# A change to a kernel

A Trainium2 kernel in raw Bass. Each change is traced through the code before it is run; then its result is given, and at the end why.

## The inputs

From the reference program:

~~~python
kernel_name = 'mk_gnn_resnorm_d4_gnn_r32_5a6bf7'
~~~

The reference program's inputs, by name, type and shape:

~~~text
x: float32 [3125, 128]
src: int32 [100000]
dst: int32 [100000]
edge_attr_64: float32 [100000, 64]
edge_type_32: int32 [100000]
edge_type_500: int32 [100000]
L0_gnn_rel_embedding: float32 [500, 128]
L0_gnn_W_e1: float32 [128, 384]
L0_gnn_W_e2: float32 [1, 128]
L1_gnn_Wq: float32 [128, 128]
L1_gnn_bq: float32 [128]
L1_gnn_Wk: float32 [128, 128]
L1_gnn_bk: float32 [128]
L1_gnn_Wv: float32 [128, 128]
L1_gnn_bv: float32 [128]
L1_gnn_We: float32 [64, 128]
L1_gnn_Wskip: float32 [128, 128]
L1_gnn_bskip: float32 [128]
L1_gnn_g1: float32 [128]
L1_gnn_b1: float32 [128]
L1_gnn_g2: float32 [128]
L1_gnn_b2: float32 [128]
L1_gnn_Wf1: float32 [128, 512]
L1_gnn_bf1: float32 [512]
L1_gnn_Wf2: float32 [512, 128]
L1_gnn_bf2: float32 [128]
L2_gnn_W_r: float32 [32, 128, 128]
L2_gnn_Wq_w: float32 [128, 128]
L2_gnn_Wq_b: float32 [128]
L2_gnn_Wk_w: float32 [384, 128]
L2_gnn_Wk_b: float32 [128]
L2_gnn_rule_emb: float32 [100, 128]
L2_gnn_bias: float32 [128]
L2_gnn_ln_gamma: float32 [128]
L2_gnn_ln_beta: float32 [128]
L2_gnn_rule_ids: int32 [4]
L3_gnn_W1_l: float32 [128, 128]
L3_gnn_W1_r: float32 [128, 128]
L3_gnn_att1: float32 [4, 32]
L3_gnn_b1: float32 [128]
L3_gnn_W2_l: float32 [128, 128]
L3_gnn_W2_r: float32 [128, 128]
L3_gnn_att2: float32 [4, 32]
L3_gnn_b2: float32 [128]
~~~

## The kernel

This version passes the check below. Parts that the changes do not touch are left out, as marked.

~~~python
import concourse.bass as bass
from concourse import mybir
from contextlib import ExitStack, contextmanager
F32, BF16 = mybir.dt.float32, mybir.dt.bfloat16
I32, U32, U16, U8 = mybir.dt.int32, mybir.dt.uint32, mybir.dt.uint16, mybir.dt.uint8
ALU = mybir.AluOpType
ACT = mybir.ActivationFunctionType
AX = mybir.AxisListType
ENG = mybir.EngineType
P = 128
N, E, D = 3125, 100000, 128
NT = (N + P - 1) // P
NPAD = NT * P
NLAST = N - (NT - 1) * P
RELS, TYPES = 500, 32
ED = 64
ROWS = 125
ECOL = E // ROWS
PAIR = 2 * P
U = 4
C = 16
HD = 8
G = 2 * -(-((E + (PAIR - 1) * NT) // PAIR) // C)
SEQ = G * P
# ... lines 25 to 39 left out
LQ = 164
class Count:
    def __init__(self, sem):
        self.sem, self.n = sem, 0
    def inc(self, ins, k=1):
        ins.then_inc(self.sem, k)
        self.n += k
    def wait(self, eng):
        eng.wait_ge(self.sem, self.n)
    def link(self, eng, ins):
        self.inc(ins)
        self.wait(eng)
# ... lines 52 to 56 left out
    def inc(self, ins):
        ins.then_inc(self.count.sem, 1)
        self.k += 1
    def wait(self, eng):
        eng.wait_ge(self.count.sem, self.i * self.per + (self.count.n + self.k))
    def link(self, eng, ins):
        self.inc(ins)
        self.wait(eng)
# ... lines 65 to 69 left out
def bc(ap, axis, n):
    u = ap.unsqueeze(axis)
    shape = list(u.shape)
    shape[axis] = n
    return u.to_broadcast(shape)
def gnn_kernel(nc, A, out):
    ctx = ExitStack()
    with ctx:
        nc_dram = lambda name, shape, dt=F32: nc.dram_tensor("scr_" + name, shape, dt, kind="Internal")
        def sb(name, shape, dt=F32):
            return ctx.enter_context(nc.sbuf_tensor("sb_" + name, shape, dt))
# ... lines 81 to 85 left out
        class Phase:
# ... lines 87 to 90 left out
            def __call__(self, name):
                self.counts.append(Count(self.stack.enter_context(nc.semaphore(name))))
# ... lines 93 to 99 left out
                    def _(sp):
                        for c in self.counts:
                            sp.sem_clear(c.sem)
# ... lines 103 to 106 left out
        d_msg = nc_dram("tab_msg", [NPAD * TYPES, 2 * D])
# ... lines 108 to 110 left out
        X = sb("x", [P, NT, D])
        ACC = sb("acc", [P, NT, W0])
        QT = sb("qt", [P, NT * LQ])
        ident = sb("ident", [P, P])
# ... lines 115 to 117 left out
        ones = sb("ones", [P, P])
# ... lines 119 to 135 left out
        FW = sb("fw", [P, SEQ])
        TT = sb("tt", [P, SEQ])
        KEPT = sb("kept", [P, 4 * G * C])
        signs = sb("signs", [P, 7])
        flips = sb("flips", [P, 7])
        PS = ctx.enter_context(nc.psum_tensor("psum", [P, 8, 512], F32))
        def over(buf, at, shape, dt=F32, parts=P):
# ... lines 143 to 156 left out
        at = Marks()
# ... lines 158 to 202 left out
        LAF = LA[:, :, :, :].rearrange("p g c h -> p (g c h)")
# ... lines 204 to 243 left out
                def _(sp):
                    for t, name in ((dst, "dst"), (kind, "edge_type_32"), (src, "src"), (rel, "edge_type_500")):
                        s_l.inc(sp.dma_start(t, A[name].rearrange("(p c) -> p c", p=ROWS)), 16)
# ... lines 247 to 303 left out
                def _(pe):
                    pe.wait_ge(s_v.sem, at.counted)
                    add_counts(pe, s_pe, NT)
# ... lines 307 to 311 left out
                def _(pool):
                    s_p.inc(pool.iota(ENDS, [[2 * P, BOTH]], base=2 * P - 1 - NILS, channel_multiplier=0,
                                      allow_small_or_imprecise_dtypes=True))
# ... lines 315 to 325 left out
                def _(pe):
                    pe.wait_ge(s_v.sem, 2)
                    add_counts(pe, s_pe, BOTH)
# ... lines 329 to 405 left out
                def _(pool):
                    fetch_attrs(pool, attrs)
                @block.sync
                def _(sp):
                    store_attrs(sp, stores)
# ... lines 411 to 423 left out
                def _(pool):
                    s_p.inc(pool.iota(tile_no, [[1, 8]], base=0, channel_multiplier=8, allow_small_or_imprecise_dtypes=True))
                    fetch_attrs(pool, attrs)
# ... lines 427 to 454 left out
                def _(sp):
                    store_attrs(sp, stores)
                @block.scalar
                def _(act):
                    for h in range(2):
                        act.wait_ge(s_pe.sem, h + 3)
                        s_c.inc(act.activation(to[:, 0, h * 4:(h + 1) * 4, :],
                                               PS[:, 6 + h, 0:4 * Q].rearrange("p (b q) -> p b q", b=4), ACT.Copy))
# ... lines 463 to 542 left out
        def turn(tag, src, dst, wide, attrs=(0, 0), stores=(0, 0)):
# ... lines 544 to 546 left out
            s_here = [sem(f"{tag}_here{h}") for h in range(2)]
# ... lines 548 to 569 left out
                def _(pool):
                    fetch_attrs(pool, attrs)
                @block.sync
                def _(sp):
                    store_attrs(sp, stores)
# ... lines 575 to 597 left out
        both = lambda place, h: place[:, h * P:(h + 1) * P]
# ... lines 599 to 617 left out
                def _(dve):
                    s_v.link(dve, dve.tensor_scalar(keyi, KEYI.rearrange("p c g -> p g c"), 6, None, ALU.logical_shift_right))
                    s_v.inc(dve.tensor_copy(REP.rearrange("p (g c h) -> p g c h", c=C, h=HD), bc(keyi, 3, HD)))
                @block.gpsimd
                def _(pool):
                    fetch_attrs(pool, attrs)
                @block.sync
                def _(sp):
                    store_attrs(sp, stores)
        def repeated_kinds(tag, attrs, stores):
# ... lines 628 to 630 left out
            H = HD // 2
# ... lines 632 to 647 left out
                def _(pool):
                    fetch_attrs(pool, attrs)
                @block.sync
                def _(sp):
                    store_attrs(sp, stores)
        def flags(tag, kinds, attrs, stores):
# ... lines 654 to 656 left out
            up, down = (up4, down4) if kinds else (up8, down8)
# ... lines 658 to 661 left out
                def _(pe):
                    pe.matmul(PS[:, 2, 0:1], up[:, :], keys_of[:, n - 1:n], start=True, stop=True)
                    pe.matmul(PS[:, 2, 1:2], down[:, :], keys_of[:, 0:1], start=True, stop=True).then_inc(s_pe.sem, 1)
# ... lines 665 to 687 left out
                def _(pool):
                    fetch_attrs(pool, attrs)
                @block.sync
                def _(sp):
                    store_attrs(sp, stores)
# ... lines 693 to 698 left out
                def _(dve):
                    for index, w in ((src_i, 1), (prj_i, 3)):
                        s_v.inc(dve.tensor_copy(gc(index), LIST.rearrange("p c g w -> p w g c")[:, w]))
                @block.sync
                def _(sp):
                    store_attrs(sp, stores)
                    attr_kept_all(sp)
        WCAT = over(TT, 0, [512])
        BIAS = over(TT, 512, [512], F32, 1)
# ... lines 708 to 710 left out
        HID = over(LAF, 0, [NT, D])
        def project(tag, src, width, keep, adds, sends, bias=True, attrs=(0, 0), room=0, own=None):
            sem = Phase()
            s_t, s_pe, s_a, s_v = sem(tag + "_t"), sem(tag + "_pe"), sem(tag + "_a"), sem(tag + "_v")
            s_st = [sem(f"{tag}_st{j}") for j in range(5)]
            s_here, s_stored = sem(tag + "_here"), sem(tag + "_stored")
            turns, whole = NT // 5, 16 * len(sends)
            qt = QT[:, 0:NT * (keep + room)].rearrange("p (t q) -> p t q", q=keep + room)[:, :, 0:keep]
            with sem.block() as block:
# ... lines 720 to 736 left out
                def _(pool):
                    fetch_attrs(pool, attrs)
# ... lines 739 to 765 left out
                def _(sp):
                    base = sends[0][0]
                    with sp.Fori(0, turns) as i:
                        for j in range(5):
                            sp.wait_ge(s_v.sem, i * 5 + j + 6)
                            for a, b, table in sends:
                                if table is d_msg:
                                    to = table[:, :].rearrange("(t p r) o -> t p r o", p=P, r=TYPES)[bass.ds(i * 5 + j, 1), :, :, D:2 * D]
# ... lines 774 to 781 left out
        class Norms:
# ... lines 783 to 785 left out
            def norm(self, dve, x, scratch, gamma=None, beta=None):
                v, mean, var = self.s_v, self.mean, self.var
# ... lines 788 to 800 left out
            def roots(self, act):
                for n in self.asked:
                    act.wait_ge(self.s_v.sem, n)
                    act.activation(self.var, self.var, ACT.Sqrt).then_inc(self.s_a.sem, 1)
        row_of = lambda name: A[name].rearrange("(a n) -> a n", a=1)
        rows_of = lambda name: row_of(name).to_broadcast([P, D])
# ... lines 807 to 832 left out
        def tiles_of(eng, which, table, at, n=C, top=NT - 1):
# ... lines 834 to 837 left out
        def scores(tag, kind, table, width, qw):
# ... lines 839 to 843 left out
            s_spill, s_stored = [sem(f"{tag}_spill{k}") for k in range(T)], sem(tag + "_stored")
            s_oh, s_ohT, s_ohc, s_q = (sem(tag + x) for x in ("_oh", "_ohT", "_ohc", "_q"))
            s_v, s_at, s_atc, s_e = sem(tag + "_v"), sem(tag + "_at"), sem(tag + "_atc"), sem(tag + "_e")
            qt = QT[:, 0:NT * qw].rearrange("p (t q) -> p t q", q=qw)
# ... lines 848 to 851 left out
            def turned(b):
                return PS[:, b, 0:U * P // 2].bitcast(BF16).rearrange("p (a d) -> p a d", d=P)
# ... lines 854 to 1038 left out
        def softmax(tag, flag, whole, H, divide, scale=1.0, own=False):
            sem = Phase()
            s_v, s_pe, s_a = sem(tag + "_v"), sem(tag + "_pe"), sem(tag + "_a")
            stages = []
# ... lines 1043 to 1113 left out
                def _(act):
                    act.wait_ge(s_v.sem, at.shifted)
                    act.activation(XS, XS, ACT.Exp, scale=-scale if own else scale).then_inc(s_a.sem, 1)
# ... lines 1117 to 1121 left out
        def aggregate(tag, heads, add, eps=0.0):
# ... lines 1123 to 1134 left out
            M = G // 2
# ... lines 1136 to 1139 left out
            def ready(m, k, e):
                return m * per + (start + (k - 1) * (2 + U) + 1 + e)
            with sem.block() as block:
                @block.vector
                def _(dve):
# ... lines 1145 to 1187 left out
                    to = ACC[:, :, 0:D]
# ... lines 1189 to 1207 left out
                def _(pe):
                    pe.sem_inc(s_sum.sem, T)
                    with pe.Fori(0, M) as m:
                        for k in range(T):
                            pe.wait_ge(s_v.sem, ready(m, k, 1))
# ... lines 1213 to 1219 left out
                def _(act):
                    with act.Fori(0, M) as m:
                        for k in range(T):
                            act.wait_ge(s_sum.sem, m * T + (k - 1 + T))
                            for e in range(2):
# ... lines 1225 to 1229 left out
                                act.activation(hot(nth), places(OHBS, k)[:, e, :, :], ACT.Copy).then_inc(s_oh.sem, 1)
# ... lines 1231 to 1235 left out
                def _(sp):
# ... lines 1237 to 1242 left out
                    with sp.Fori(0, M - 1) as m:
                        for k in range(T):
                            sp.wait_ge(s_v.sem, ready(m, k, 1))
                            sp.sem_inc(s_gate.sem, 1)
                            sp.wait_ge(s_oh.sem, m * (2 * T) + (2 * k + 2))
                            sp.sem_inc(s_gate.sem, 1)
                            load(m + 1, k)
        QT0 = QT[:, 0:NT * (D + 1)].rearrange("p (t q) -> p t q", q=D + 1)
        RELS = over(FW, 5200, [4, W0], F32, ROWS)
        ALPHAS = over(TT, 2400, [NT, P])
        def layer0_tables(attrs, more):
# ... lines 1254 to 1259 left out
            sem = Phase()
            s_l, s_v, s_pe = sem("l0w_l"), sem("l0w_v"), sem("l0w_pe")
            with sem.block() as block:
                @block.sync
                def _(sp):
                    s_l.inc(sp.dma_start(W1, A["L0_gnn_W_e1"].rearrange("d (a f) -> d a f", a=3)), 16)
                    s_l.inc(sp.dma_start(w2, A["L0_gnn_W_e2"].rearrange("a d -> d a")), 16)
                    s_l.inc(sp.dma_start(REL, A["L0_gnn_rel_embedding"].rearrange("(t p) d -> p t d", p=ROWS)), 16)
                @block.gpsimd
                def _(pool):
                    fetch_attrs(pool, attrs)
# ... lines 1271 to 1284 left out
                def _(dve):
                    s_v.inc(dve.memset(BIAS, 0.0))
                    s_v.inc(dve.memset(WCAT, 0.0))
                    s_v.wait(dve)
# ... lines 1289 to 1300 left out
        def source_rows(attrs, stores):
            each = over(XT, 0, [NT, P])
            flat = lambda t: t.rearrange("p t n -> p (t n)")
            sem = Phase()
            s_v, s_pe, s_a = sem("l0r_v"), sem("l0r_pe"), sem("l0r_a")
# ... lines 1306 to 1308 left out
                def _(dve):
                    s_v.inc(dve.tensor_tensor(each, bc(ident[:, :], 1, NT), bc(QT0[:, :, D], 2, P), ALU.mult))
                @block.tensor
                def _(pe):
                    pe.wait_ge(s_v.sem, 1)
                    for b in range(-(-whole // 512)):
                        a, z = b * 512, min(whole, b * 512 + 512)
                        s_pe.inc(pe.matmul(PS[:, b, 0:z - a], ones[:, :], flat(each)[:, a:z], start=True, stop=True))
                @block.gpsimd
                def _(pool):
                    fetch_attrs(pool, attrs)
                @block.sync
                def _(sp):
                    store_attrs(sp, stores)
                @block.scalar
                def _(act):
                    for b in range(-(-whole // 512)):
                        a, z = b * 512, min(whole, b * 512 + 512)
                        act.wait_ge(s_pe.sem, b + 1)
                        s_a.inc(act.activation(flat(ALPHAS)[:, a:z], PS[:, b, 0:z - a], ACT.Copy))
        def layer0_edges(tag):
# ... lines 1330 to 1336 left out
            sem = Phase()
            s_done, s_v, s_oh, s_t, s_tc, s_rel, s_hot, s_sum = (sem(tag + x) for x in
# ... lines 1339 to 1347 left out
            turned = lambda k: PS[:, 4 + k % 2, 0:256].bitcast(BF16)
            with sem.block() as block:
                @block.gpsimd
                def _(pool):
                    def rows(i):
                        for k in range(T):
                            pool.wait_ge(s_done.sem, i * T + k + 1)
                            pool.sem_inc(s_gate.sem, 1)
                            gather(pool, I1[:, k, :], d_dst[:, :], RA[:, k, :, :], s_land[k])
                    pool.sem_inc(attr_kept[SLOTS].sem, 16)
                    with pool.Fori(0, HOSTED) as i:
# ... lines 1359 to 1363 left out
                        pool.sem_inc(attr_gate.sem, 1)
# ... lines 1365 to 1368 left out
                def _(sp):
                    with sp.Fori(0, HOSTED) as i:
                        sp.wait_ge(attr_here[SLOTS].sem, i * (16 * U) + 16 * U)
                        sp.dma_start(d_attr[bass.ds(i, 1), :, C - U:C, :].rearrange("g p c d -> (g p) c d"),
                                     ATTRS[:, SLOTS, :, :]).then_inc(attr_kept[SLOTS].sem, 16)
                @block.vector
                def _(dve):
                    def rel_one_hots(k, at):
                        one_hot(dve, ONE[:, k, :, :], rdl, at).then_inc(s_oh.sem, 1)
                    def add(t, tiles):
                        for j in range(U):
                            acc = ACC[:, bass.ds(tiles[j], 1), :]
                            t.link(dve, dve.tensor_tensor(acc, acc, sums[:, j:j + 1, 0:W0], ALU.add))
# ... lines 1382 to 1388 left out
                    dve.sem_inc(s_v.sem, per)
# ... lines 1390 to 1414 left out
                def _(pe):
                    def turn_one_hots(k):
                        for j in range(U):
                            m = pe.transpose(turned(k)[:, j * P:(j + 1) * P], ONE[:, k, j, :], ident16[:, :])
                        m.then_inc(s_t.sem, 1)
# ... lines 1420 to 1432 left out
                    pe.wait_ge(s_tc.sem, 1)
# ... lines 1434 to 1436 left out
                    with pe.Fori(0, EG) as i:
                        parts = tiles_of(pe, ENG.PE, rbt, i * C + U, C, 3)
                        for k in range(T):
                            pe.wait_ge(s_oh.sem, i * T + k + 3)
                            turn_one_hots((k + 2) % T)
                            pe.wait_ge(s_tc.sem, i * T + k + 2)
# ... lines 1443 to 1448 left out
                def _(act):
                    def copy_one_hots(k):
                        act.activation(ONET[:, k, :, :].rearrange("p a d -> p (a d)"), turned(k), ACT.Copy)\
                           .then_inc(s_tc.sem, 1)
# ... lines 1453 to 1456 left out
                    for k in range(2):
                        act.wait_ge(s_t.sem, k + 1)
                        copy_one_hots(k)
                    s_made.inc(distances(0, 0))
                    with act.Fori(0, EG) as i:
                        t = Step(s_made, i, T * made)
                        for k in range(T):
# ... lines 1464 to 1467 left out
                            for j in range(U):
                                ins = act.activation(HOT[:, k, j, :], HOT[:, k, j, :], ACT.Relu, scale=less[:, j:j + 1],
                                                     bias=weight[:, j:j + 1])
                            ins.then_inc(s_hot.sem, 1)
                            act.wait_ge(s_t.sem, i * T + k + 3)
# ... lines 1473 to 1477 left out
        def layer0_nodes(attrs, stores):
            sem = Phase()
            s_v, s_a = sem("l0f_v"), sem("l0f_a")
            norms = Norms(s_v, s_a)
            S, Z = over(TT, 4200, [NT]), over(TT, 4232, [NT])
            own = over(FW, 0, [NT, D])
            with sem.block() as block:
                @block.vector
                def _(dve):
# ... lines 1487 to 1490 left out
                    v.wait(dve)
# ... lines 1492 to 1494 left out
                    v.link(dve, dve.tensor_tensor(own, own, bc(Z, 2, D), ALU.mult))
                    v.link(dve, dve.tensor_tensor(X[:, :, :], X[:, :, :], own, ALU.add))
                    norms.norm(dve, X[:, :, :], own)
                @block.gpsimd
                def _(pool):
                    fetch_attrs(pool, attrs)
                @block.sync
                def _(sp):
                    store_attrs(sp, stores)
                @block.scalar
                def _(act):
                    norms.roots(act)
        def layer1_tables(attrs):
            sem = Phase()
            s_l, s_v = sem("l1w_l"), sem("l1w_v")
            names = ("q", "k", "v", "skip")
            with sem.block() as block:
                @block.sync
                def _(sp):
                    for n, w in enumerate(names):
                        s_l.inc(sp.dma_start(WCAT[:, n * D:(n + 1) * D], A["L1_gnn_W" + w][:, :]), 16)
                        s_l.inc(sp.dma_start(BIAS[:, n * D:(n + 1) * D], row_of("L1_gnn_b" + w)), 16)
                    s_l.wait(sp)
                @block.vector
                def _(dve):
                    dve.wait_ge(s_l.sem, 128)
                    s_v.inc(dve.tensor_scalar(WCAT[:, 0:D], WCAT[:, 0:D], 0.25, None, ALU.mult))
                    s_v.inc(dve.tensor_scalar(BIAS[:, 0:D], BIAS[:, 0:D], 0.25, None, ALU.mult))
            project("l1p", X, 4 * D, D, (3 * D, 4 * D), [(D, 3 * D, d_kv)], attrs=attrs)
        def layer1():
            sem = Phase()
            s_l = sem("l1e_l")
            with sem.block() as block:
                @block.sync
                def _(sp):
                    s_l.inc(sp.dma_start(WE, A["L1_gnn_We"][:, :]), 16)
                    s_l.wait(sp)
            scores("l1s", "mha", d_kv, 2 * D, D)
            turn("l1ta", from_columns(LAF, True), to_columns(XT, True), True)
# ... lines 1534 to 1632 stand in the diff
            WQ = over(FW, 256, [D])
            WQT = over(FW, 384, [D])
            KM = over(FW, 512, [TYPES + 4])
            HREL = over(FW, 576, [TYPES])
            HRUL = over(FW, 640, [4])
            BQ = over(FW, 656, [1])
# ... lines 1639 to 1658 stand in the diff
                    pool.indirect_dma_start(out=RULE, out_offset=None, in_=A["L2_gnn_rule_emb"][:, :],
                                            in_offset=bass.IndirectOffsetOnAxis(ap=RID, axis=0)).then_inc(s_r.sem, 16)
                    s_r.n += 16
                    s_r.wait(pool)
# ... lines 1663 to 1771 stand in the diff
            turn("l2tb", from_columns(XT, False), to_halves, False)
            ROW2 = over(FW, 3200, [3, D])
            sem = Phase()
            s_l, s_v = sem("l2m_l"), sem("l2m_v")
            with sem.block() as block:
                @block.vector
                def _(dve):
                    al = ALPHA.rearrange("p (g c) -> p g c", c=C)
                    s_v.link(dve, dve.tensor_reduce(al, LA4, AX.X, ALU.add))
                    s_v.inc(dve.tensor_scalar(al, al, 0.25, None, ALU.mult))
            aggregate("l2g", 0, False)
            sem = Phase()
            s_l, s_v, s_a = sem("l2f_l"), sem("l2f_v"), sem("l2f_a")
            norms = Norms(s_v, s_a)
            H = ACC[:, :, 0:D]
            with sem.block() as block:
                @block.sync
                def _(sp):
                    for n, w in enumerate(("bias", "ln_gamma", "ln_beta")):
                        s_l.inc(sp.dma_start(ROW2[:, n, :], rows_of("L2_gnn_" + w)), 16)
                @block.vector
                def _(dve):
                    dve.wait_ge(s_l.sem, 48)
                    s_v.link(dve, dve.tensor_tensor(H, H, bc(ROW2[:, 0, :], 1, NT), ALU.add))
                    norms.norm(dve, H, over(FW, 0, [NT, D]), ROW2[:, 1, :], ROW2[:, 2, :])
                    s_v.link(dve, dve.tensor_scalar(H, H, 0.0, None, ALU.max))
                    s_v.link(dve, dve.tensor_tensor(X[:, :, :], X[:, :, :], H, ALU.add))
                    norms.norm(dve, X[:, :, :], over(FW, 0, [NT, D]))
                @block.scalar
                def _(act):
                    norms.roots(act)
        def gatv2(n, src, final):
            tag = f"l3{n}"
            sem = Phase()
            s_l = sem(tag + "w_l")
            with sem.block() as block:
                @block.sync
                def _(sp):
                    s_l.inc(sp.dma_start(WCAT[:, 0:D], A[f"L3_gnn_W{n}_r"][:, :]), 16)
# ... lines 1811 to 1813 left out
                    s_l.wait(sp)
            project(tag + "p", src, 2 * D, D, None, [(D, 2 * D, d_xl)], bias=False, room=4, own=(D, 2 * D))
            sem = Phase()
            s_v = sem(tag + "o_v")
            qt = QT[:, 0:NT * (D + 4)].rearrange("p (t q) -> p t q", q=D + 4)
# ... lines 1819 to 1832 left out
            sem = Phase()
            s_l, s_v, s_a = sem(tag + "f_l"), sem(tag + "f_v"), sem(tag + "f_a")
            norms = Norms(s_v, s_a)
            H = ACC[:, :, 0:D]
            with sem.block() as block:
                @block.sync
                def _(sp):
                    s_l.inc(sp.dma_start(ROW1, rows_of(f"L3_gnn_b{n}")), 16)
                    s_l.wait(sp)
                    if final:
# ... lines 1843 to 1845 left out
                        s_l.wait(sp)
# ... lines 1847 to 1859 left out
                def _(act):
                    norms.roots(act)
# ... lines 1862 to 1899 left out
~~~

## The check

Each version is built for the chip and then run in the instruction-level simulator with its race detector on. The run must end, and the outputs must be finite and agree with the reference within bounds. A version can fail by a data race, a semaphore race, a deadlock, NaN or inf, wrong values, a read of memory that it has not written, or a refusal by the build. The simulator fills memory that was never written with NaN and refuses most reads of bytes that still belong to an earlier tile.

## Change 1, to the kernel above

~~~diff
--- before.py
+++ after.py
@@ -1534,99 +1534,6 @@
             softmax("l1x", cD, whole_d, HD, False)
             turn("l1tb", from_columns(XT, True), to_columns(LAF, True), True)
             aggregate("l1g", HD, True)
-            RWS = over(FW, 3200, [4, D])
-            WF1 = over(FW, 3712, [4 * D])
-            WF2 = over(FW, 4224, [4, D])
-            BF1 = over(FW, 4736, [4])
-            BF2 = over(TT, 4300, [D], F32, 1)
-            H = ACC[:, :, 0:D]
-            sem = Phase()
-            s_l, s_v, s_a = sem("l1f_l"), sem("l1f_v"), sem("l1f_a")
-            norms = Norms(s_v, s_a)
-            with sem.block() as block:
-                @block.sync
-                def _(sp):
-                    for n, w in enumerate(("g1", "b1", "g2", "b2")):
-                        s_l.inc(sp.dma_start(RWS[:, n, :], rows_of("L1_gnn_" + w)), 16)
-                    s_l.inc(sp.dma_start(WF1, A["L1_gnn_Wf1"][:, :]), 16)
-                    s_l.inc(sp.dma_start(WF2, A["L1_gnn_Wf2"].rearrange("(c p) d -> p c d", p=P)), 16)
-                    s_l.inc(sp.dma_start(BF1, A["L1_gnn_bf1"].rearrange("(c p) -> p c", p=P),
-                                         allow_slow_non_contiguous=True), 16)
-                    s_l.inc(sp.dma_start(BF2, row_of("L1_gnn_bf2")), 16)
-                    s_l.wait(sp)
-                @block.vector
-                def _(dve):
-                    dve.wait_ge(s_l.sem, 128)
-                    norms.norm(dve, H, over(FW, 0, [NT, D]), RWS[:, 0, :], RWS[:, 1, :])
-                @block.scalar
-                def _(act):
-                    norms.roots(act)
-            hin, hT = over(TT, 0, [5, P]), over(TT, 640, [5, P])
-            gT = over(TT, 1280, [5, 4, P])
-            sem = Phase()
-            s_t, s_tc, s_up, s_g, s_dn, s_add = (sem("ffn" + x) for x in ("_t", "_tc", "_up", "_g", "_dn", "_add"))
-            s_here = sem("ffn_here")
-            with sem.block() as block:
-                @block.gpsimd
-                def _(pool):
-                    pool.sem_inc(s_t.sem, 1)
-                    with pool.Fori(0, NT // 5) as i:
-                        pool.wait_ge(s_t.sem, i * 5 + 1)
-                        pool.tensor_copy(hin, H[:, bass.ds(i * 5, 5), :]).then_inc(s_here.sem, 1)
-                @block.tensor
-                def _(pe):
-                    def up(i, j):
-                        pe.transpose(PS[:, 0, 0:P], hin[:, j, :], ident[:, :]).then_inc(s_t.sem, 1)
-                        pe.wait_ge(s_tc.sem, i * 5 + j + 1)
-                        for c in range(4):
-                            m = pe.matmul(PS[:, 1 + j, c * P:(c + 1) * P], WF1[:, c * P:(c + 1) * P], hT[:, j, :],
-                                          start=True, stop=True)
-                        m.then_inc(s_up.sem, 1)
-                    pe.sem_inc(s_add.sem, 1)
-                    with pe.Fori(0, NT // 5) as i:
-                        pe.wait_ge(s_here.sem, i + 1)
-                        up(i, 0)
-                        for j in range(5):
-                            if j < 4:
-                                up(i, j + 1)
-                            pe.wait_ge(s_g.sem, (i * 5 + j) * 4 + 4)
-                            pe.wait_ge(s_add.sem, i * 5 + j + 1)
-                            for c in range(4):
-                                pe.matmul(PS[:, 6, 0:D], gT[:, j, c, :], WF2[:, c, :], start=c == 0, stop=False)
-                            pe.matmul(PS[:, 6, 0:D], ones[0:1, :], BF2, start=False, stop=True).then_inc(s_dn.sem, 1)
-                @block.scalar
-                def _(act):
-                    with act.Fori(0, NT // 5) as i:
-                        for j in range(5):
-                            act.wait_ge(s_up.sem, i * 5 + j + 1)
-                            for c in range(4):
-                                act.activation(gT[:, j, c, :], PS[:, 1 + j, c * P:(c + 1) * P], ACT.Gelu, bias=BF1[:, c:c + 1])\
-                                   .then_inc(s_g.sem, 1)
-                @block.vector
-                def _(dve):
-                    def turned(i, j):
-                        dve.wait_ge(s_t.sem, i * 5 + j + 2)
-                        dve.tensor_copy(hT[:, j, :], PS[:, 0, 0:P]).then_inc(s_tc.sem, 1)
-                    with dve.Fori(0, NT // 5) as i:
-                        turned(i, 0)
-                        for j in range(5):
-                            if j < 4:
-                                turned(i, j + 1)
-                            dve.wait_ge(s_dn.sem, i * 5 + j + 1)
-                            at = bass.ds(i * 5 + j, 1)
-                            dve.tensor_tensor(HID[:, at, :], H[:, at, :], PS[:, 6:7, 0:D], ALU.add).then_inc(s_add.sem, 1)
-            sem = Phase()
-            s_v, s_a = sem("l1n_v"), sem("l1n_a")
-            norms = Norms(s_v, s_a)
-            with sem.block() as block:
-                @block.vector
-                def _(dve):
-                    norms.norm(dve, HID, over(FW, 0, [NT, D]), RWS[:, 2, :], RWS[:, 3, :])
-                    s_v.link(dve, dve.tensor_tensor(X[:, :, :], X[:, :, :], HID, ALU.add))
-                    norms.norm(dve, X[:, :, :], over(FW, 0, [NT, D]))
-                @block.scalar
-                def _(act):
-                    norms.roots(act)
         def layer2():
             WR = over(XT, 0, [TYPES, D])
             WK2, WK3 = over(FW, 0, [D]), over(FW, 128, [D])
@@ -1639,20 +1546,58 @@
             RID = over(FW, 660, [1], U32, 4)
             RULE = over(FW, 700, [D], F32, 4)
             M = TYPES + 4
-            sem = Phase()
-            s_l, s_v, s_pe, s_id = sem("l2w_l"), sem("l2w_v"), sem("l2w_pe"), sem("l2w_id")
+            RWS = over(KEPT, 0, [4, D])
+            WF1 = over(KEPT, 512, [4 * D])
+            WF2 = over(KEPT, 1024, [4, D])
+            BF1 = over(KEPT, 1536, [4])
+            BF2 = over(KEPT, 1600, [D], F32, 1)
+            H = ACC[:, :, 0:D]
+            FIRST = 3
+            scratch = over(TT, 1024, [FIRST, D])
+            xT, hT = over(TT, 1408, [P]), over(TT, 1536, [P])
+            gT = over(TT, 1664, [4, P])
+            mean, var = over(TT, 2200, [FIRST]), over(TT, 2204, [FIRST])
+            stages = [over(FW, 1024, [4, 512]), over(FW, 1024 + 2048, [4, 512])]
+            KEY = over(FW, 5500, [D])
+            qt = QT[:, 0:NT * LQ].rearrange("p (t q) -> p t q", q=LQ)
+            WRF = WR.rearrange("p r o -> p (r o)")
+            target = d_msg[:, :].rearrange("(t p r) o -> t p r o", p=P, r=TYPES)
+            sem = Phase()
+            s_l, s_w, s_id, s_v, s_a = sem("l2w_l"), sem("l2w_w"), sem("l2w_id"), sem("l2w_v"), sem("l2w_a")
             s_r, = sem.rows_moved(1)
-            with sem.block() as block:
-                @block.sync
-                def _(sp):
+            s_t, s_xt, s_up, s_g, s_dn, s_add = (sem("ffn" + x) for x in ("_t", "_xt", "_up", "_g", "_dn", "_add"))
+            s_prep, s_prepc = sem("l2w_prep"), sem("l2w_prepc")
+            s_pe, s_c, s_key = sem("pr_pe"), [sem(f"pr_c{h}") for h in range(2)], sem("pr_key")
+            s_st, s_kept, s_sent = [sem(f"pr_st{h}") for h in range(2)], sem("pr_kept"), sem("pr_sent")
+            ready, entered, rooted, roots = {}, {}, {}, []
+            turned, moved_in = {}, {}
+            def bank(n):
+                return PS[:, n % 2 + 2 * (n // 2 % 2), :]
+            with sem.block() as block:
+                @block.sync
+                def _(sp):
+                    for n, w in enumerate(("g1", "b1", "g2", "b2")):
+                        s_l.inc(sp.dma_start(RWS[:, n, :], rows_of("L1_gnn_" + w)), 16)
+                    s_l.inc(sp.dma_start(WF1, A["L1_gnn_Wf1"][:, :]), 16)
+                    s_l.inc(sp.dma_start(WF2, A["L1_gnn_Wf2"].rearrange("(c p) d -> p c d", p=P)), 16)
+                    s_l.inc(sp.dma_start(BF1, A["L1_gnn_bf1"].rearrange("(c p) -> p c", p=P),
+                                         allow_slow_non_contiguous=True), 16)
+                    s_l.inc(sp.dma_start(BF2, row_of("L1_gnn_bf2")), 16)
                     s_id.inc(sp.dma_start(RID.bitcast(I32), A["L2_gnn_rule_ids"].rearrange("(p a) -> p a", a=1)), 16)
                     wk = A["L2_gnn_Wk_w"].rearrange("(a f) d -> a f d", a=3)
                     for t, src in ((WR, A["L2_gnn_W_r"].rearrange("r f o -> f r o")), (WQ, A["L2_gnn_Wq_w"][:, :]),
                                    (WCAT[:, 0:D], A["L2_gnn_Wq_w"][:, :]), (WCAT[:, LQ:LQ + D], wk[0]), (WK2, wk[1]), (WK3, wk[2]),
                                    (BIAS[:, 0:D], row_of("L2_gnn_Wq_b")), (BIAS[:, LQ:LQ + D], row_of("L2_gnn_Wk_b")),
                                    (BQ, A["L2_gnn_Wq_b"].rearrange("(p a) -> p a", a=1))):
-                        s_l.inc(sp.dma_start(t, src), 16)
-                    s_l.wait(sp)
+                        s_w.inc(sp.dma_start(t, src), 16)
+                    for i in range(NT):
+                        for m in range(2):
+                            for h in range(2):
+                                sp.wait_ge(s_c[h].sem, i * 4 + 2 * m + 2)
+                            sp.dma_start(target[i, :, m * 16:(m + 1) * 16, 0:D],
+                                         stages[m].rearrange("p a (r o) -> p (a r) o", o=D)).then_inc(s_st[m].sem, 16)
+                    for s in (s_st[0], s_st[1], s_sent):
+                        sp.wait_ge(s.sem, NT * 16)
                 @block.gpsimd
                 def _(pool):
                     pool.wait_ge(s_id.sem, 16)
@@ -1663,109 +1608,198 @@
                 @block.vector
                 def _(dve):
                     v = s_v
-                    dve.wait_ge(s_l.sem, 9 * 16)
-                    v.link(dve, dve.tensor_reduce(HREL, WR, AX.X, ALU.add))
-                    v.link(dve, dve.tensor_scalar(HREL, HREL, 1.0 / D, None, ALU.mult))
-                    dve.wait_ge(s_pe.sem, 1)
-                    v.inc(dve.tensor_copy(HRUL, PS[:, 0, 0:4]))
-                    v.inc(dve.tensor_copy(WQT, PS[:, 1, 0:D]))
-                    dve.wait_ge(s_pe.sem, 2)
-                    v.inc(dve.tensor_copy(KM[:, 0:TYPES], PS[:, 2, 0:TYPES]))
-                    v.inc(dve.tensor_copy(KM[:, TYPES:M], PS[:, 2, TYPES:M]))
-                    dve.wait_ge(s_pe.sem, 3)
-                    v.inc(dve.tensor_copy(WCAT[:, D:LQ], PS[:, 3, 0:M]))
-                    v.inc(dve.tensor_copy(BIAS[:, D:LQ], PS[0:1, 4, 0:M]))
+                    def norm(x, name, gamma=None, beta=None):
+                        n = x.shape[1]
+                        mu, va = mean[:, 0:n], var[:, 0:n]
+                        v.link(dve, dve.tensor_reduce(mu, x, AX.X, ALU.add))
+                        v.link(dve, dve.tensor_scalar(mu, mu, 1.0 / D, None, ALU.mult))
+                        v.link(dve, dve.tensor_tensor(x, x, bc(mu, 2, D), ALU.subtract))
+                        v.link(dve, dve.tensor_tensor(scratch[:, 0:n, :], x, x, ALU.mult))
+                        v.link(dve, dve.tensor_reduce(va, scratch[:, 0:n, :], AX.X, ALU.add))
+                        v.link(dve, dve.tensor_scalar(va, va, 1.0 / D, 1e-5, ALU.mult, ALU.add))
+                        roots.append(name)
+                        rooted[name] = (v.n, va)
+                        dve.wait_ge(s_a.sem, len(roots))
+                        v.link(dve, dve.reciprocal(va, va))
+                        v.link(dve, dve.tensor_tensor(x, x, bc(va, 2, D), ALU.mult))
+                        if gamma is not None:
+                            v.link(dve, dve.tensor_tensor(x, x, bc(gamma, 1, n), ALU.mult))
+                            v.link(dve, dve.tensor_tensor(x, x, bc(beta, 1, n), ALU.add))
+                    def enter(a, b):
+                        norm(H[:, a:b, :], ("in", a), RWS[:, 0, :], RWS[:, 1, :])
+                        for f in range(a, b):
+                            entered[f] = v.n
+                    def leave(a, b):
+                        dve.wait_ge(s_add.sem, b)
+                        hid, x = HID[:, a:b, :], X[:, a:b, :]
+                        norm(hid, ("hid", a), RWS[:, 2, :], RWS[:, 3, :])
+                        v.link(dve, dve.tensor_tensor(x, x, hid, ALU.add))
+                        norm(x, ("out", a))
+                        for f in range(a, b):
+                            ready[f] = v.n
+                    def add(f):
+                        dve.wait_ge(s_dn.sem, f + 1)
+                        dve.tensor_tensor(HID[:, f, :], H[:, f, :], PS[:, 7, 0:D], ALU.add).then_inc(s_add.sem, 1)
+                    def copy(i, n):
+                        if i:
+                            dve.wait_ge(s_st[n // 4].sem, i * 16)
+                        dve.wait_ge(s_pe.sem, i * 8 + n + 1)
+                        dve.tensor_copy(stages[n // 4][:, n % 4, :], bank(n)).then_inc(s_c[0].sem, 1)
+                    def keys(i):
+                        dve.wait_ge(s_key.sem, i + 1)
+                        dve.tensor_copy(qt[:, i, :], PS[:, 5, 0:LQ])
+                        if i:
+                            dve.wait_ge(s_sent.sem, i * 16)
+                        dve.tensor_copy(KEY, PS[:, 5, LQ:LQ + D]).then_inc(s_kept.sem, 1)
+                    dve.wait_ge(s_l.sem, 8 * 16)
+                    enter(0, FIRST)
+                    dve.wait_ge(s_w.sem, 9 * 16)
+                    s_prepc.link(dve, dve.tensor_reduce(HREL, WR, AX.X, ALU.add))
+                    s_prepc.inc(dve.tensor_scalar(HREL, HREL, 1.0 / D, None, ALU.mult))
+                    dve.wait_ge(s_prep.sem, 1)
+                    s_prepc.inc(dve.tensor_copy(HRUL, PS[:, 0, 0:4]))
+                    s_prepc.inc(dve.tensor_copy(WQT, PS[:, 1, 0:D]))
+                    enter(FIRST, FIRST + 2)
+                    dve.wait_ge(s_prep.sem, 2)
+                    s_prepc.inc(dve.tensor_copy(KM[:, 0:TYPES], PS[:, 2, 0:TYPES]))
+                    s_prepc.inc(dve.tensor_copy(KM[:, TYPES:M], PS[:, 2, TYPES:M]))
+                    dve.wait_ge(s_prep.sem, 3)
+                    s_prepc.inc(dve.tensor_copy(WCAT[:, D:LQ], PS[:, 3, 0:M]))
+                    s_prepc.inc(dve.tensor_copy(BIAS[:, D:LQ], PS[0:1, 5, 0:M]))
+                    for f in range(FIRST):
+                        add(f)
+                    leave(0, FIRST)
+                    for i in range(NT):
+                        for n in (0, 2, 4):
+                            copy(i, n)
+                        keys(i)
+                        copy(i, 6)
+                        if i + FIRST < NT:
+                            add(i + FIRST)
+                        if i % 2 and i + 2 < NT:
+                            leave(i + 2, i + 4)
+                        if i % 2 == 0 and i + 5 < NT:
+                            enter(i + 5, i + 7)
                 @block.tensor
                 def _(pe):
-                    pe.wait_ge(s_l.sem, 9 * 16)
+                    def turn(what, source):
+                        pe.transpose(PS[:, 4, (what[0] == "h") * P:(what[0] == "h") * P + P], source, ident[:, :])\
+                          .then_inc(s_t.sem, 1)
+                        s_t.n += 1
+                        turned[what] = s_t.n
+                    def turn_h(f):
+                        pe.wait_ge(s_v.sem, entered[f])
+                        turn(("h", f), H[:, f, :])
+                    def up(f):
+                        pe.wait_ge(s_xt.sem, turned["h", f])
+                        for c in range(4):
+                            m = pe.matmul(PS[:, 6, c * P:(c + 1) * P], WF1[:, c * P:(c + 1) * P], hT, start=True, stop=True)
+                        m.then_inc(s_up.sem, 1)
+                    def down(f):
+                        pe.wait_ge(s_g.sem, f * 4 + 4)
+                        if f:
+                            pe.wait_ge(s_add.sem, f)
+                        for c in range(4):
+                            pe.matmul(PS[:, 7, 0:D], gT[:, c, :], WF2[:, c, :], start=c == 0, stop=False)
+                        pe.matmul(PS[:, 7, 0:D], ones[0:1, :], BF2, start=False, stop=True).then_inc(s_dn.sem, 1)
+                    def product(i, n):
+                        q = i * 4 + n // 2
+                        if q >= 2:
+                            pe.wait_ge(s_c[n % 2].sem, q - 1)
+                        pe.matmul(bank(n), xT, WRF[:, n * 512:(n + 1) * 512], start=True, stop=True).then_inc(s_pe.sem, 1)
+                    def keys(i):
+                        if i:
+                            pe.wait_ge(s_kept.sem, i)
+                        pe.matmul(PS[:, 5, 0:LQ + D], xT, WCAT[:, 0:LQ + D], start=True, stop=False)
+                        pe.matmul(PS[:, 5, 0:LQ + D], ones[0:1, :], BIAS[:, 0:LQ + D], start=False, stop=True)\
+                          .then_inc(s_key.sem, 1)
+                    turn_h(0)
+                    pe.wait_ge(s_w.sem, 9 * 16)
                     s_r.wait(pe)
                     pe.transpose(PS[:, 0, 0:4], RULE, ident[0:4, 0:4])
-                    pe.transpose(PS[:, 1, 0:D], WQ, ident[:, :]).then_inc(s_pe.sem, 1)
-                    pe.wait_ge(s_v.sem, 4)
+                    pe.transpose(PS[:, 1, 0:D], WQ, ident[:, :]).then_inc(s_prep.sem, 1)
+                    up(0)
+                    pe.wait_ge(s_prepc.sem, 4)
                     pe.matmul(PS[:, 2, 0:TYPES], WK2, HREL, start=True, stop=True)
-                    pe.matmul(PS[:, 2, TYPES:M], WK3, HRUL, start=True, stop=True).then_inc(s_pe.sem, 1)
-                    pe.wait_ge(s_v.sem, 6)
+                    pe.matmul(PS[:, 2, TYPES:M], WK3, HRUL, start=True, stop=True).then_inc(s_prep.sem, 1)
+                    down(0)
+                    turn_h(1)
+                    up(1)
+                    pe.wait_ge(s_prepc.sem, 6)
                     pe.matmul(PS[:, 3, 0:M], WQT, KM, start=True, stop=True)
-                    pe.matmul(PS[0:1, 4, 0:M], BQ, KM, start=True, stop=True).then_inc(s_pe.sem, 1)
-            stages = [over(FW, 1024, [4, 512]), over(FW, 1024 + 2048, [4, 512])]
-            xT = over(FW, 5200, [P])
-            sem = Phase()
-            s_here, s_stored = sem("pr_here"), sem("pr_stored")
-            xin = over(FW, 5330, [1, P])
-            s_t, s_tc, s_pe, s_c = sem("pr_t"), sem("pr_tc"), sem("pr_pe"), [sem(f"pr_c{h}") for h in range(2)]
-            s_st, s_key, s_kept, s_sent = [sem(f"pr_st{h}") for h in range(2)], sem("pr_key"), sem("pr_kept"), sem("pr_sent")
-            KEY = over(FW, 5500, [2, D])
-            qt = QT[:, 0:NT * LQ].rearrange("p (t q) -> p t q", q=LQ)
-            WRF = WR.rearrange("p r o -> p (r o)")
-            target = d_msg[:, :].rearrange("(t p r) o -> t p r o", p=P, r=TYPES)
-            with sem.block() as block:
-                @block.gpsimd
-                def _(pool):
-                    with pool.Fori(0, NT) as i:
-                        pool.wait_ge(s_t.sem, i + 1)
-                        pool.tensor_copy(xin, X[:, bass.ds(i, 1), :]).then_inc(s_here.sem, 1)
-                @block.tensor
-                def _(pe):
-                    pe.sem_inc(s_t.sem, 1)
-                    with pe.Fori(0, NT) as i:
-                        pe.wait_ge(s_here.sem, i + 1)
-                        pe.transpose(PS[:, 4, 0:P], xin.rearrange("p a d -> p (a d)"), ident[:, :]).then_inc(s_t.sem, 1)
-                        pe.wait_ge(s_tc.sem, i + 1)
-                        for n in range(8):
-                            pe.wait_ge(s_c[n % 2].sem, i * 4 + n // 2 + 1)
-                            pe.matmul(PS[:, n % 2 + 2 * (n // 2 % 2), :], xT, WRF[:, n * 512:(n + 1) * 512],
-                                      start=True, stop=True).then_inc(s_pe.sem, 1)
-                            if n == 3:
-                                pe.wait_ge(s_kept.sem, i + 1)
-                                pe.matmul(PS[:, 5, 0:LQ + D], xT, WCAT[:, 0:LQ + D], start=True, stop=False)
-                                pe.matmul(PS[:, 5, 0:LQ + D], ones[0:1, :], BIAS[:, 0:LQ + D], start=False, stop=True)\
-                                  .then_inc(s_key.sem, 1)
-                def copies(eng, copy, h):
-                    eng.sem_inc(s_c[h].sem, 2)
-                    with eng.Fori(0, NT) as i:
-                        if h == 1:
-                            eng.wait_ge(s_t.sem, i + 2)
-                            copy(xT, PS[:, 4, 0:P]).then_inc(s_tc.sem, 1)
-                        for n in range(h, 8, 2):
-                            m = n // 4
-                            eng.wait_ge(s_stored.sem, i * 2 + m + 1)
-                            eng.wait_ge(s_pe.sem, i * 8 + n + 1)
-                            copy(stages[m][:, n % 4, :], PS[:, n % 2 + 2 * (n // 2 % 2), :]).then_inc(s_c[h].sem, 1)
-                        if h == 0:
-                            eng.wait_ge(s_key.sem, i + 1)
-                            copy(qt[:, bass.ds(i, 1), :], PS[:, 5:6, 0:LQ])
-                            eng.wait_ge(s_sent.sem, i * 16 + 16)
-                            copy(KEY[:, 0, :], PS[:, 5, LQ:LQ + D]).then_inc(s_kept.sem, 1)
-                        else:
-                            eng.wait_ge(s_kept.sem, i + 2)
-                            eng.dma_start(target[bass.ds(i, 1), :, :, D:2 * D].rearrange("t p r o -> (t p) r o"),
-                                          bc(KEY[:, 0, :], 1, TYPES)).then_inc(s_sent.sem, 16)
-                @block.vector
-                def _(dve):
-                    dve.sem_inc(s_kept.sem, 1)
-                    copies(dve, dve.tensor_copy, 0)
+                    pe.matmul(PS[0:1, 5, 0:M], BQ, KM, start=True, stop=True).then_inc(s_prep.sem, 1)
+                    down(1)
+                    for f in range(2, FIRST):
+                        turn_h(f)
+                        up(f)
+                        down(f)
+                    pe.wait_ge(s_prepc.sem, 8)
+                    for i in range(NT):
+                        f = i + FIRST
+                        pe.wait_ge(s_v.sem, ready[i])
+                        if f < NT:
+                            turn_h(f)
+                        turn(("x", i), X[:, i, :])
+                        pe.wait_ge(s_xt.sem, turned["x", i])
+                        product(i, 0)
+                        product(i, 1)
+                        if f < NT:
+                            up(f)
+                        product(i, 2)
+                        product(i, 3)
+                        keys(i)
+                        product(i, 4)
+                        product(i, 5)
+                        if f < NT:
+                            down(f)
+                        product(i, 6)
+                        product(i, 7)
                 @block.scalar
                 def _(act):
-                    copies(act, lambda o, i: act.activation(o, i, ACT.Copy), 1)
-                @block.sync
-                def _(sp):
-                    def send(i, m):
-                        for h in range(2):
-                            sp.wait_ge(s_c[h].sem, i * 4 + (2 * m + 4))
-                        sp.dma_start(target[bass.ds(i, 1), :, m * 16:(m + 1) * 16, 0:D].rearrange("t p r o -> (t p) r o"),
-                                     stages[m].rearrange("p a (r o) -> p (a r) o", o=D)).then_inc(s_st[m].sem, 16)
-                    sp.sem_inc(s_stored.sem, 1)
-                    sp.sem_inc(s_st[1].sem, 16)
-                    sp.sem_inc(s_sent.sem, 16)
-                    with sp.Fori(0, NT) as i:
-                        send(i, 0)
-                        sp.wait_ge(s_st[1].sem, i * 16 + 16)
-                        sp.sem_inc(s_stored.sem, 1)
-                        send(i, 1)
-                        sp.wait_ge(s_st[0].sem, i * 16 + 16)
-                        sp.sem_inc(s_stored.sem, 1)
-                    sp.wait_ge(s_st[1].sem, NT * 16 + 16)
-                    sp.wait_ge(s_sent.sem, NT * 16 + 16)
+                    def root(name):
+                        n, va = rooted[name]
+                        act.wait_ge(s_v.sem, n)
+                        act.activation(va, va, ACT.Sqrt).then_inc(s_a.sem, 1)
+                    def column(what, to, last):
+                        act.wait_ge(s_t.sem, turned[last])
+                        at = (what[0] == "h") * P
+                        act.activation(to, PS[:, 4, at:at + P], ACT.Copy).then_inc(s_xt.sem, 1)
+                    def gelu(f):
+                        act.wait_ge(s_up.sem, f + 1)
+                        for c in range(4):
+                            act.activation(gT[:, c, :], PS[:, 6, c * P:(c + 1) * P], ACT.Gelu, bias=BF1[:, c:c + 1])\
+                               .then_inc(s_g.sem, 1)
+                    def copy(i, n):
+                        if i:
+                            act.wait_ge(s_st[n // 4].sem, i * 16)
+                        act.wait_ge(s_pe.sem, i * 8 + n + 1)
+                        act.activation(stages[n // 4][:, n % 4, :], bank(n), ACT.Copy).then_inc(s_c[1].sem, 1)
+                    act.wait_ge(s_l.sem, 8 * 16)
+                    root(("in", 0))
+                    for f in range(FIRST):
+                        column(("h", f), hT, ("h", f))
+                        gelu(f)
+                        if f == 0:
+                            root(("in", FIRST))
+                    root(("hid", 0))
+                    root(("out", 0))
+                    for i in range(NT):
+                        if i + FIRST < NT:
+                            column(("h", i + FIRST), hT, ("x", i))
+                        column(("x", i), xT, ("x", i))
+                        copy(i, 1)
+                        copy(i, 3)
+                        if i + FIRST < NT:
+                            gelu(i + FIRST)
+                        copy(i, 5)
+                        act.wait_ge(s_kept.sem, i + 1)
+                        act.dma_start(target[i, :, :, D:2 * D], bc(KEY, 1, TYPES)).then_inc(s_sent.sem, 16)
+                        copy(i, 7)
+                        if i % 2 and i + 2 < NT:
+                            root(("hid", i + 2))
+                            root(("out", i + 2))
+                        if i % 2 == 0 and i + 5 < NT:
+                            root(("in", i + 5))
             scores("l2s", "rules", d_msg, 2 * D, LQ)
             turn("l2ta", from_halves, to_columns(XT, False), False)
             softmax("l2x", cK4, whole_k, HD // 2, True, float(D) ** -0.5)
~~~

### Trace

1. The hunks in order.
 - Hunk 1 removes layer 1's last norms, the FFN block and the residual block.
 - Hunk 2 adds RWS, WF1, WF2, BF1 and BF2 in KEPT. It puts scratch, xT, hT, gT, mean and var in TT 1024..2207, keeps the stages in FW, makes 21 semaphores, and has sync load on `s_l`, `s_w` and `s_id` and then store the stages.
 - Hunk 3 puts norms, FFN adds, preparation and projection copies on vector. Tensor gets turns (bank 4), up (6), down (7), products (0..3) and keys (5). Scalar gets roots, columns, Gelu, odd copies and the key DMA.

2. Constants: NT = 3252//128 = 25. G = 2*26 = 52, so SEQ is 6656 and KEPT has 4*52*16 = 3328 columns. BF2 ends at column 1728, in bounds. In TT, WCAT takes 0..511, BIAS 512..1023, scratch 1024..1407, xT 1408..1535, hT 1536..1663, gT 1664..2175, mean 2200..2202 and var 2204..2206. None overlap. In FW, the weights end at 827, the stages fill 1024..5119 and KEY fills 5500..5627.

3. Is WR in XT safe beside HID in LAF? `turn("l1tb", from_columns(XT, True), to_columns(LAF, True), True)` uses XT and LAF as source and destination, which suggests separate storage, though their declarations are left out. The old norm scratch at FW 0..3199 would have hit WK2, WQ and HREL, but the new `scratch` is in TT. What else lives in KEPT at this time is in left-out lines. That stays a residual risk.

4. Loads: `s_l` counts 4+1+1+1+1 = 8 DMAs against `8 * 16`. `s_w` counts WR, WQ, two WCAT, WK2, WK3, two BIAS and BQ, 9 DMAs against `9 * 16`. Each wait asks for the full total, so partial increments cannot meet it. Tensor reads WF1 without an `s_l` wait; it first waits `s_v` at `entered[0]`, which vector reaches only after its own `s_l` wait. RULE is covered by `s_r.wait(pe)`.

5. Trace-time dictionaries: vector is traced before tensor and scalar, so `entered`, `ready` and `rooted` exist. Tensor fills `turned` before scalar reads it. Enter covers 0..2, 3..4, then 5,6 at i=0 up to 23,24 at i=18. Leave covers 0..2, then 3,4 at i=1 up to 23,24 at i=21. No key is missing.

6. Preparation, run by hand. Vector's `s_prepc` goes 1, 2 (HREL), 3, 4 (HRUL, WQT), 5, 6 (KM), 7, 8 (WCAT, BIAS). Tensor waits 4, 6 and 8 in matching places. Does `enter(3,5)` lock up? It needs `s_a` at 2; scalar gives that after `gelu(0)`, which needs `up(0)`, issued before tensor's wait for 4. It closes. `down(1)` needs `s_add` 1 from `add(0)`, after vector's wait for `s_prep` 3; tensor issues that matmul before `down(1)`.

7. Root order on vector is in0, in3, hid0, out0, in5 (i=0), hid3, out3 (i=1), in7 (i=2). Scalar's list is the same, and the last are in23 at i=18 and hid23, out23 at i=21. The `s_a` values match.

8. Bank 4: turns are h0, h1, h2, h3, x0, h4, x1 and so on, and columns follow that order. At i=0 scalar waits `turned["x",0]` = 5 before reading either half, so no tensor write is pending. The next turn, at i=1, follows tensor's wait `s_xt` 5. Tail trips have only x turns, in the same order. Could xT be overwritten under `product(i-1, 7)`? The x transpose is later on tensor, and the Trainium skill states that matmuls complete in program order, so its semaphore covers the product. hT closes the same way, as `up(f-1)` precedes the next turn.

9. Banks 6 and 7: `up(f)` follows `down(f-1)`, which waited `s_g` at 4f, so Gelu's reads are done. gT is rewritten only after `s_up` f+1, later than `down(f-1)`. `down(f)` waits `s_add` f, so the previous add has read bank 7. The accumulation group there has no interleaved start.

10. Banks 0..3: n=4 of i=0 has q=2 and waits `s_c` 1, the copy of n=0 on the same bank. At i=12, n=0, q=48 waits 47, the copy of (11,4). At i=24, n=7, q=99 waits 98, the copy of (24,3). Vector reads even banks and scalar odd ones. Bank 5's preparation row is read before `s_prepc` 8, and later keys wait `s_kept` i.

11. Deadlock in a full trip i=1: columns, products 0 and 1, `up(4)`, products 2 and 3, keys, products 4 and 5. Scalar copies 1 and 3, then runs `gelu(4)`, which tensor's `down(4)` awaits. Scalar's key DMA needs `s_kept` 2, which vector reaches after product 4. Products 6 and 7 follow. Vector then adds tile 4 and leaves 3 and 4. Tensor's trip 3 needs that leave; trip 2 needs `ready[2]`, already met. No cycle.

12. Stores: stage m at trip i is sent at both `s_c` >= 4i+2m+2, and rewritten after `s_st` 16i. The next DMA on that semaphore needs both engines' new copies, so only one is in flight. KEY uses `s_kept` and `s_sent` alternately. Sync waits 400 on each of the three at the end.

13. Vector chains use `v.link`. `leave` waits `s_add` b (3, 5, ... 25) before reading HID, so the same-engine read after write is covered. The key DMA is issued from scalar with shapes [128,32,128] on both sides; the stage rearranges to [128,16,128], matching `m * 16:(m + 1) * 16`.

14. Forecast: the riskiest access visible is xT and hT rewriting, closed by scalar's wait on the later transpose. The remaining doubt is KEPT's unseen contents, which could turn values wrong. Printed lines point to a pass.

Verdict before the run: it passes the check (chance of passing: 77 in 100).

### Result

The version passed the check. It also gave the right result on a Trainium2 chip.

## Why change 1 passed

A near version failed with a data race:

~~~text
PsumBankConflict: PSUM bank conflict (core 0): Activation READ(psum) and the earlier PE WRITE(psum) both use PSUM bank 4, partitions 0-31, and nothing orders them: the earlier instruction is PE instruction #7727 and engine Activation is only synchronized with PE instructions through #7726.
Prior Instruction I-13880 :  PE Matmult wait:S[l2w_v]>=20 out=[dt.float32@psum_set+2176:[[4096, 128], [1, 128]]] in=[dt.float32@sb_ident_set:[[128, 128], [1, 128]], dt.float32@sb_acc_set+390:[[3250, 128], [1, 128]]] start_tensor_calc=True stop_tensor_calc=True is_transpose=True tile_size=(128, 128) tile_position=(0, 0)  update:S[ffn_t]++1
[cut]
~~~

From that version to this one:

~~~diff
--- before.py
+++ after.py
@@ -1738,7 +1738,7 @@
                         f = i + FIRST
                         pe.wait_ge(s_v.sem, ready[i])
-                        turn(("x", i), X[:, i, :])
                         if f < NT:
                             turn_h(f)
+                        turn(("x", i), X[:, i, :])
                         pe.wait_ge(s_xt.sem, turned["x", i])
                         product(i, 0)
@@ -1761,6 +1761,6 @@
                         act.wait_ge(s_v.sem, n)
                         act.activation(va, va, ACT.Sqrt).then_inc(s_a.sem, 1)
-                    def column(what, to):
-                        act.wait_ge(s_t.sem, turned[what])
+                    def column(what, to, last):
+                        act.wait_ge(s_t.sem, turned[last])
                         at = (what[0] == "h") * P
                         act.activation(to, PS[:, 4, at:at + P], ACT.Copy).then_inc(s_xt.sem, 1)
@@ -1778,5 +1778,5 @@
                     root(("in", 0))
                     for f in range(FIRST):
-                        column(("h", f), hT)
+                        column(("h", f), hT, ("h", f))
                         gelu(f)
                         if f == 0:
@@ -1785,7 +1785,7 @@
                     root(("out", 0))
                     for i in range(NT):
-                        column(("x", i), xT)
                         if i + FIRST < NT:
-                            column(("h", i + FIRST), hT)
+                            column(("h", i + FIRST), hT, ("x", i))
+                        column(("x", i), xT, ("x", i))
                         copy(i, 1)
                         copy(i, 3)
~~~

The easiest place to break is PSUM bank 4, which holds two transposes per trip: `("x", i)` in columns 0..127 and `("h", f)` in 128..255. The Trainium skill's PSUM page states that two different engines on one bank and quadrant collide even at disjoint columns, so disjoint halves protect nothing.

The near version issued the x transpose, then the h transpose, while scalar waited only for `turned["x", i]` before reading. Its message names the pair. The PE write at psum+2176 is 4*512+128, the h half of bank 4. The source offset 390 is 3*130, so tile 3, and `S[l2w_v]>=20` is `entered[3]` after two ten-link `enter` calls. That is `turn_h(3)`, instruction #7727. Activation was ordered only through #7726, likely the x transpose, and its read is likely `column(("x", 0), xT)`.

Here `turn_h(f)` precedes `turn(("x", i), ...)`, and both columns wait for `turned["x", i]`, 5 at i=0. PE completes matmuls in program order, so both writes are done. In the other direction, `pe.wait_ge(s_xt.sem, turned["x", i])` holds later transposes until both reads are done, because scalar's h column increments first and its x column last. In the three start-up tiles `up(f)` waits likewise before the next turn.

The trace in hindsight. The forecast was right. Step 8 decided it: it found that scalar waits for 5 before reading either half of bank 4, and that the next turn waits for `s_xt` 5. Steps 9 and 10 close banks 0..3, 5, 6 and 7, and their counts of 47, 98 and 4f recount correctly. Step 14 names the rewriting of xT and hT as riskiest, where the near run points at the shared bank itself. Step 3 rested on left-out lines, for XT beside LAF and for what KEPT holds. The pass shows no harm from either in this test, and the chip's right result agrees with that.

To carry over. When two transposes share a PSUM bank and another engine reads one half, check that the reader waits for the last write issued to that bank, and that the next write waits for the last read, even where the columns are disjoint.
